# A change to a kernel

A Trainium2 kernel in raw Bass. Each change is traced through the code before it is run; then its result is given, and at the end why.

## The kernel

This version passes the check below. Lines that stand in the diff are not repeated here, as marked.

~~~python
from contextlib import ExitStack
import concourse.bass as bass
from concourse import mybir
F32 = mybir.dt.float32
F32R = mybir.dt.float32r
I32 = mybir.dt.int32
ALU = mybir.AluOpType
ACT = mybir.ActivationFunctionType
P = 128
BATCH, FIELDS, EMB = 2048, 40, 32
DENSE = 16
H1, H2 = 512, 256
TILES = BATCH // P
CHUNK = 2 * P
# ... lines 15 to 104 stand in the diff
        def psum(name, shape):
            return ctx.enter_context(nc.psum_tensor(name, shape, F32))
# ... lines 107 to 153 stand in the diff
        top3_done = sem("top3_done")
        y_ready = sem("y_ready")
        y_out = sem("y_out")
        block = ctx.enter_context(nc.Block())
        @block.sync
        def _(sp):
            def weights_of(s):
                if s >= STAGE:
                    sp.wait_ge(w_low, s - STAGE + 1)
# ... lines 163 to 209 stand in the diff
            def sources(t, g):
                q = GROUPS * t + g
# ... lines 212 to 305 stand in the diff
            def weights_high(s):
                act.wait_ge(w_in[s % STAGE], 64 * (s // STAGE + 1))
# ... lines 308 to 390 stand in the diff
            def weights_low(s):
                dve.wait_ge(w_high, s + 1)
# ... lines 393 to 442 stand in the diff
    import concourse.bacc as bacc
    from concourse.bass_utils import run_bass_kernel_spmd
    nc = bacc.Bacc("TRN2", target_bir_lowering=False, num_devices=1)
    arrays = {}
    def given(name, a):
        arrays[name] = np.ascontiguousarray(a)
        return nc.dram_tensor(name, a.shape, mybir.dt.from_np(a.dtype), kind="ExternalInput").ap()
# ... lines 450 to 467 stand in the diff
                    w1[row + n:112:28, -1] = w1_in[k]
# ... lines 469 to 477 stand in the diff
        given("b_top1_d", np.asarray(inputs["b_top1"]).reshape(O1, P).T),
        given("w_top2_d", np.asarray(inputs["W_top2"]).reshape(O1, P, H2).transpose(1, 0, 2)),
# ... lines 480 to 485 stand in the diff
    r = run_bass_kernel_spmd(nc, [arrays], core_ids=[0])
    return r.results[0]["y_d"].reshape(BATCH, 1)
~~~

## The check

Each version is built for the chip and then run in the instruction-level simulator with its race detector on. The run must end, and the outputs must be finite and agree with the reference within bounds. A version can fail by a data race, a semaphore race, a deadlock, NaN or inf, wrong values, a read of memory that it has not written, or a refusal by the build. The simulator fills memory that was never written with NaN and refuses most reads of bytes that still belong to an earlier tile. The race detector takes semaphore waits and drains, with what follows from them, as order. Queue order serves between TensorE's matmuls and transposes, except in the row-tile case below; on another engine it does not order a compute instruction's write after an earlier compute instruction's read, whatever the distance. It also counts as data races, when nothing orders them, two engines on one PSUM bank and 32-partition quadrant, reads included; two matmuls from different row tiles of one tiling mode into one bank and quadrant; and two Pool instructions in which different Q7 cores both read or both write the same 16 partitions, the cores being counted from each operand's start partition. A wait on an engine's compute instruction covers its earlier compute instructions. Most reads of SBUF or PSUM bytes last written under another tensor's name are refused, padding included.

## Change 1, to the kernel above

~~~diff
--- before.py
+++ after.py
@@ -15,90 +15,115 @@
 CHUNKS = BATCH // CHUNK
 O1, O2 = H1 // P, H2 // P
 BLOCK, SMALL = 16, 8
+HOT = (6, 23, 26, 30)
+HOTS = len(HOT)
+ORDER = [f for f in range(FIELDS) if f not in HOT] + list(HOT)
+GATHERED = FIELDS - HOTS
 GROUP = 8
-GROUPS = FIELDS // GROUP
+GROUPS = 5
 A1, A2, B1, B2, S1 = range(GROUPS)
+GROUP_SIZE = [GROUP, GROUP, GROUP, GROUP, SMALL - HOTS]
+RAWS, ETS = 6, 3
+QUARTER = 4
 V_A, V_B, V_S, V_ROW = 0, 24, 48, 60
+VOCAB, PART = 1000, 125
+PARTS = VOCAB // PART
+PAIRS = HOTS // 2
+HOT_RING = 3
 SLOTS = 25
+PIECES, A_BANKS = 2 * SLOTS, 3
 CLASSES = 7
 CLASS_OF = [s // 4 for s in range(24)] + [6]
 CLASS_END = [3, 7, 11, 15, 19, 23, 24]
-ROWS = [120, 128, 128, 120, 128, 128, 112]
+ROWS = [120, 128, 120, 128, 128, 128, 112]
 BUF_OF = [0, 1, 0, 1, 0, 1, 2]
-def slot_pieces(s):
-    k = CLASS_OF[s]
-    if k in (0, 3):
-        base, v = (0, V_A) if k == 0 else (BLOCK, V_B)
-        n = 8 if s % 4 < 2 else 7
-        out = []
-        for u in range(4):
-            j = 4 * (s % 4) + u
-            out.append((base + j, 256 * u, [base + (j + 1 + i) % BLOCK for i in range(n)]))
-        return out
-    if k in (1, 2):
-        first, base = BLOCK + 2 * (s - 4), 0
-    elif k == 4:
-        first, base = 2 * BLOCK + 2 * (s - 16), 0
-    elif k == 5:
-        first, base = 2 * BLOCK + 2 * (s - 20), BLOCK
-    else:
-        out = []
-        for j in range(SMALL):
-            n = 4 if j < 4 else 3
-            at = 128 * j if j < 4 else 512 + 96 * (j - 4)
-            out.append((2 * BLOCK + j, at, [2 * BLOCK + (j + 1 + i) % SMALL for i in range(n)]))
-        return out
-    return [(first + u, 512 * u, [base + i for i in range(BLOCK)]) for u in range(2)]
+OWN, CROSS = (0, 2), (1, 3, 4, 5)
+Z_BANKS = 2
+def sources_of_slot(s):
+    k, at = CLASS_OF[s], s % 4
+    if k in OWN:
+        base = 0 if k == 0 else BLOCK
+        n = 8 if at < 2 else 7
+        return [(base + 4 * at + u, 256 * u, [base + (4 * at + u + 1 + i) % BLOCK for i in range(n)]) for u in range(4)]
+    if k in CROSS:
+        first = {1: BLOCK, 3: BLOCK + GROUP, 4: 2 * BLOCK, 5: 2 * BLOCK}[k] + 2 * at
+        base = BLOCK if k == 5 else 0
+        return [(first + u, 512 * u, [base + i for i in range(BLOCK)]) for u in range(2)]
+    out = []
+    for j in range(SMALL):
+        n = 4 if j < 4 else 3
+        out.append((2 * BLOCK + j, 128 * j if j < 4 else 512 + 96 * (j - 4),
+                    [2 * BLOCK + (j + 1 + i) % SMALL for i in range(n)]))
+    return out
 def k_base(s):
     k, at = CLASS_OF[s], s % 4
-    if k in (0, 3) and at > 1:
+    if k in OWN and at > 1:
         return 64 + 28 * (at - 2)
     return 0 if k == 6 else 32 * at
-PIECES = [slot_pieces(s) for s in range(SLOTS)]
-W_WIDTH = [sum(EMB * len(x[2]) for x in PIECES[s]) for s in range(SLOTS)]
+SOURCES = [sources_of_slot(s) for s in range(SLOTS)]
+W_WIDTH = [sum(EMB * len(x[2]) for x in SOURCES[s]) for s in range(SLOTS)]
 W_AT = [sum(W_WIDTH[:s]) for s in range(SLOTS + 1)]
-assert len({frozenset((j, i)) for x in PIECES for j, _, met in x for i in met}) == FIELDS * (FIELDS - 1) // 2
+assert len({frozenset((j, i)) for x in SOURCES for j, _, met in x for i in met}) == FIELDS * (FIELDS - 1) // 2
 assert W_AT[SLOTS] == FIELDS * (FIELDS - 1) // 2 * EMB
-HI_AT = [-8, -6, -2, 2, 9]
-LO_AT = [-8, -6, -2, 2, 9]
-T_AT = [-7, -5, -1, 3, 10]
-COPY_AT = [-6, -4, 0, 4, 11]
-V_AT = [-5, -4, 2, 5, 12]
+HI_AT = [-9, -7, -2, 2, 8]
+T_AT = [-8, -6, -1, 3, 9]
+COPY_AT = [-7, -5, 0, 4, 10]
+V_AT = [-5, -4, -1, 3, 11]
 V_LAST = [19, 19, 23, 23, 24]
-ET_BUF = [0, 1, 2, 0, 3]
-ET_FROM = [0, 2, 4, 8, 16]
-ET_LAST = [15 - SLOTS, 3 - SLOTS, 13 - SLOTS, 1, 24 - SLOTS]
-Z_COPY_AT = [21, 29]
-R_AT = [[0, 0, 1, 1, 2, 2, 3, 3, 6, 6, 7, 7, 8, 8], [11, 11, 12, 12, 13, 13, 14, 14, 15, 15, 16, 16, 17, 17]]
-R_RELU_AT = [9, 18]
-T2_AT = [20, 20, 21, 21, 22, 22, 23, 23]
-T2_RELU_AT = 24
-T3_AT, Y_AT = 26, 27
-DENSE_AT = 18
+ET_FROM = [0, 2, 4, 10, 16]
+ET_LAST = [9 - SLOTS, 15 - SLOTS, 24 - SLOTS, 1, 3]
+HOT_AT = [[-23 + 3 * k for k in range(PARTS)], [1 + 2 * k for k in range(PARTS)]]
+HOT_FIRST = [-9 + k for k in range(PARTS)]
+HOT_COPY_AT = [0, 16]
+HOT_FROM = [18, 19]
+HOT_V_AT = 18
+HOT_V_COPY_AT = [19, SLOTS + 1]
+SUM_AT = [[end + 2 + i for i in range(4)] for end in CLASS_END[:6]] + [[29]]
+Z_COPY_AT = [9, 13, 17, 21, 25, 29, 30]
+R_AT = [[16, 17], [18, 19], [20, 21], [22, 23], [26, 27], [30, 31], [32, 33]]
+R_FIRST = [[26, 26], [27, 27], [28, 28], [29, 29], [30, 30], [31, 31], [32, 33]]
+R_RELU_AT = 34
+T2_AT = [35, 36]
+T2_RELU_AT = 37
+T3_AT, Y_AT = 38, 39
+DENSE_AT = 12
 W_AHEAD = 10
 STAGE = 3
 FIRST = -W_AHEAD - STAGE
 END = TILES * SLOTS
-LAST = END + Y_AT + 1
+LAST = END + Y_AT - SLOTS + 1
 def groups_at(n, at):
     return [(t, g) for g in range(GROUPS) for t in [(n - at[g]) // SLOTS]
             if (n - at[g]) % SLOTS == 0 and 0 <= t < TILES]
+def tile_at(n, at):
+    t, rest = divmod(n - at, SLOTS)
+    return t if rest == 0 and 0 <= t < TILES else None
+def hot_at(n):
+    out = []
+    for p in range(PAIRS):
+        for k in range(PARTS):
+            at = HOT_AT[p][k]
+            c, rest = divmod(n - at, 2 * SLOTS)
+            if rest == 0 and 0 < c < CHUNKS or c == 0 and rest == 0 and p:
+                out.append((c, p, k))
+            if p == 0 and n == HOT_FIRST[k]:
+                out.append((0, p, k))
+    return out
 def chunk_at(n, at):
     c, rest = divmod(n - at, 2 * SLOTS)
-    return c - 1 if rest == 0 and 1 <= c <= CHUNKS else None
+    return c if rest == 0 and 0 <= c < CHUNKS else None
 def sums_at(n):
     out = []
     for k in range(CLASSES):
-        end = CLASS_END[k]
-        slots = [end + 4] if k == 6 else [end + 2 + i for i in range(4)]
         count = 8 if k == 6 else EMB
-        for i, at in enumerate(slots):
-            t, rest = divmod(n - at, SLOTS)
-            if rest == 0 and 0 <= t < TILES:
-                out.append((t, k, range(count * i // len(slots), count * (i + 1) // len(slots)), count))
+        for i, at in enumerate(SUM_AT[k]):
+            if (t := tile_at(n, at)) is not None:
+                out.append((t, k, range(count * i // len(SUM_AT[k]), count * (i + 1) // len(SUM_AT[k])), count))
     return out
+def rows_gathered(q):
+    return 16 * sum(GROUP_SIZE[r % GROUPS] for r in range(q % RAWS, q + 1, RAWS))
 HELD_BEFORE = [4 - CLASSES, 5 - CLASSES, 0, 1, 2, 3, 6 - CLASSES]
-def build(nc, ids, tables, w, dense, w1, b1, w2, b2, w3, ident, out):
+def build(nc, ids, ids_hot, tables, w, dense, w1, b1, w2, b2, w3, ident, pick, rows, out):
     with ExitStack() as ctx:
         def sb(name, shape, dt=F32):
             return ctx.enter_context(nc.sbuf_tensor(name, shape, dt))
@@ -107,47 +132,69 @@
         def sem(name):
             return ctx.enter_context(nc.semaphore(name))
         w_sb = sb("w_sb", [P, W_AT[SLOTS]])
-        ids_sb = sb("ids_sb", [P, TILES, FIELDS], I32)
-        raw = sb("raw", [P, 2, FIELDS, EMB])
-        hl = sb("hl", [P, 2, GROUP, 2, EMB])
-        et = sb("et", [P, 4, GROUP, P])
+        ids_sb = sb("ids_sb", [P, 2, QUARTER, GATHERED], I32)
+        raw = sb("raw", [P, RAWS, GROUP, EMB])
+        hl = sb("hl", [P, GROUP, 2, EMB])
+        et = sb("et", [P, ETS, GROUP, P])
+        et_hot = sb("et_hot", [P, HOTS, CHUNK])
         vt = sb("vt", [P, EMB, V_ROW])
         prod = sb("prod", [P, 2, EMB, P])
         prod_s = sb("prod_s", [P, EMB, 28])
-        zt = sb("zt", [P, CLASSES, CHUNK])
+        zt = sb("zt", [P, CLASSES, P])
         w1_sb = sb("w1_sb", [P, CLASSES, H1])
         w2_sb = sb("w2_sb", [P, O1, H2])
         w3_sb = sb("w3_sb", [P, O2])
         b1_sb = sb("b1_sb", [P, O1])
         b2_sb = sb("b2_sb", [P, O2])
-        h1_sb = sb("h1_sb", [P, O1, CHUNK])
-        y_sb = sb("y_sb", [1, CHUNK])
-        h2_sb = sb("h2_sb", [P, O2, CHUNK])
+        h1_sb = sb("h1_sb", [P, O1, P])
+        h2_sb = sb("h2_sb", [P, O2, P])
+        y_sb = sb("y_sb", [1, P])
         id_sb = sb("id_sb", [P, P])
+        pick_sb = sb("pick_sb", [P, EMB])
+        table = sb("table", [P, HOTS, PARTS, 2, EMB])
+        hot_ids = sb("hot_ids", [P, 2, CHUNK], I32)
+        rows_sb = sb("rows_sb", [P, PARTS])
+        hot = sb("hot", [P, HOT_RING, 2, CHUNK])
         stage = [w1_sb[:].rearrange("p k o -> p (k o)")[:, 1024 * i:1024 * i + 1024] for i in range(STAGE)]
-        a_ps = psum("a_ps", [P, 2, 1024])
-        z_ps = psum("z_ps", [P, 2, 4, P])
+        table_in = prod[0:PART, 1].rearrange("p e k -> p (e k)")[:, 0:HOTS * PARTS * EMB] \
+            .rearrange("p (f k e) -> p f k e", f=HOTS, k=PARTS)
+        pick_in = prod[:, 1, EMB - 1, 0:EMB]
+        a_ps = psum("a_ps", [P, A_BANKS, 512])
+        z_ps = psum("z_ps", [P, Z_BANKS, 512])
         t_ps = psum("t_ps", [P, GROUP // 2, P])
-        h_ps = psum("h_ps", [P, 2, CHUNK])
+        o_ps = psum("o_ps", [P, 2, CHUNK])
+        h_ps = psum("h_ps", [P, O1, P])
         const_in = sem("const_in")
-        ids_in = sem("ids_in")
+        ids_in = [sem(f"ids_in{i}") for i in range(2)]
+        tables_in = sem("tables_in")
         top_in = sem("top_in")
         w_in = [sem(f"w_in{i}") for i in range(STAGE)]
         w_high = sem("w_high")
         w_low = sem("w_low")
-        gathered = [[sem(f"gathered{g}_{i}") for i in range(2)] for g in range(GROUPS)]
+        pick_ready = sem("pick_ready")
+        table_high = sem("table_high")
+        table_low = sem("table_low")
+        gathered = [sem(f"gathered{i}") for i in range(RAWS)]
         h_split = sem("h_split")
         l_split = sem("l_split")
         e_transposed = sem("e_transposed")
         e_copied = sem("e_copied")
-        et_in = [sem(f"et_in{g}") for g in range(GROUPS)]
+        et_in = [sem(f"et_in{i}") for i in range(ETS)]
         v_ready = sem("v_ready")
+        hot_ids_in = sem("hot_ids_in")
+        hot_distance = sem("hot_distance")
+        hot_ready = sem("hot_ready")
+        hot_read = sem("hot_read")
+        hot_copied = sem("hot_copied")
+        hot_in = [sem(f"hot_in{p}") for p in range(PAIRS)]
+        hot_v_done = sem("hot_v_done")
+        hot_v_ready = sem("hot_v_ready")
         a_ready = sem("a_ready")
         multiplied = sem("multiplied")
         z_summed = sem("z_summed")
         z_copied = sem("z_copied")
+        z_read = sem("z_read")
         dense_in = sem("dense_in")
-        round_done = sem("round_done")
         h1_ready = sem("h1_ready")
         top2_done = sem("top2_done")
         h2_ready = sem("h2_ready")
@@ -163,47 +210,73 @@
                 for r in range(4):
                     sp.dma_start(stage[s % STAGE][EMB * r:EMB * r + EMB, 0:W_WIDTH[s]],
                                  w[:, W_AT[s]:W_AT[s + 1]]).then_inc(w_in[s % STAGE], 16)
+            def ids_of(h):
+                if h >= 2:
+                    sp.wait_ge(v_ready, GROUPS * QUARTER * (h - 1))
+                sp.dma_start(ids_sb[:, h % 2], ids[:, QUARTER * h:QUARTER * h + QUARTER]).then_inc(ids_in[h % 2], 16)
+            def hot_ids_of(c, p):
+                if 2 * c + p:
+                    sp.wait_ge(hot_distance, PARTS * (2 * c + p))
+                sp.dma_start(hot_ids[0:PART], ids_hot[2 * p:2 * p + 2, CHUNK * c:CHUNK * c + CHUNK]
+                             .unsqueeze(0).broadcast_to([PART, 2, CHUNK])).then_inc(hot_ids_in, 16)
             def sources_of(t, g):
-                n = ET_BUF[g]
-                sp.wait_ge(e_copied, GROUPS * t + g + 1)
-                sp.dma_start(et[64:128, n, 0::2, :], et[0:64, n, 0::2, :]).then_inc(et_in[g], 16)
-                sp.dma_start(et[0:64, n, 1::2, :], et[64:128, n, 1::2, :]).then_inc(et_in[g], 16)
-            def dense_of(c):
-                if c:
-                    sp.wait_ge(round_done, 2 * c)
-                sp.dma_start(zt[112:128, CLASSES - 1, :], dense[:, CHUNK * c:CHUNK * c + CHUNK]).then_inc(dense_in, 16)
-            def result_of(c):
-                sp.wait_ge(y_ready, c + 1)
-                sp.dma_start(out[:, CHUNK * c:CHUNK * c + CHUNK], y_sb[:]).then_inc(y_out, 16)
-            sp.dma_start(ids_sb[:], ids).then_inc(ids_in, 16)
+                q, size = GROUPS * t + g, GROUP_SIZE[g]
+                n = q % ETS
+                sp.wait_ge(e_copied, q + 1)
+                sp.dma_start(et[64:128, n, 0:size:2, :], et[0:64, n, 0:size:2, :]).then_inc(et_in[n], 16)
+                sp.dma_start(et[0:64, n, 1:size:2, :], et[64:128, n, 1:size:2, :]).then_inc(et_in[n], 16)
+            def hot_sources_of(c, p):
+                sp.wait_ge(hot_copied, 2 * c + p + 1)
+                sp.dma_start(et_hot[64:128, 2 * p:2 * p + 2, :], et_hot[0:64, 2 * p:2 * p + 2, :]).then_inc(hot_in[p], 16)
+            def dense_of(t):
+                if t:
+                    sp.wait_ge(z_read, CLASSES * t)
+                sp.dma_start(zt[112:128, CLASSES - 1, :], dense[:, P * t:P * t + P]).then_inc(dense_in, 16)
+            def result_of(t):
+                sp.wait_ge(y_ready, t + 1)
+                sp.dma_start(out[:, P * t:P * t + P], y_sb[:]).then_inc(y_out, 16)
+            ids_of(0)
+            ids_of(1)
+            hot_ids_of(0, 0)
             for n in range(FIRST, LAST):
                 if 0 <= n - FIRST < SLOTS:
                     weights_of(n - FIRST)
-                if n == SLOTS:
+                if n == SLOTS - W_AHEAD + 1:
                     sp.wait_ge(w_low, SLOTS)
                     sp.dma_start(w1_sb[:], w1).then_inc(top_in, 16)
                     sp.dma_start(w2_sb[:], w2).then_inc(top_in, 16)
-                    dense_of(0)
+                for c, p, k in hot_at(n + 2):
+                    if k == PARTS - 1 and 2 * c + p + 1 < 2 * CHUNKS:
+                        hot_ids_of(c + p, 1 - p)
                 for t, g in groups_at(n, COPY_AT):
                     sources_of(t, g)
-                if (c := chunk_at(n, DENSE_AT)) is not None and c + 1 < CHUNKS:
-                    dense_of(c + 1)
-                if (c := chunk_at(n, Y_AT)) is not None:
-                    result_of(c)
-            sp.wait_ge(y_out, 16 * CHUNKS)
+                for p in range(PAIRS):
+                    if (c := chunk_at(n, HOT_COPY_AT[p])) is not None:
+                        hot_sources_of(c, p)
+                if (t := tile_at(n, DENSE_AT)) is not None:
+                    dense_of(t)
+                if (t := tile_at(n, Y_AT)) is not None:
+                    result_of(t)
+                if (t := tile_at(n, SLOTS - 1)) is not None and t % QUARTER == 0 and 0 < t < TILES - QUARTER:
+                    ids_of(t // QUARTER + 1)
+            sp.wait_ge(y_out, 16 * TILES)
         @block.gpsimd
         def _(pool):
-            pool.wait_ge(ids_in, 16)
             for t in range(TILES):
+                if t % QUARTER == 0:
+                    pool.wait_ge(ids_in[t // QUARTER % 2], 16 * (t // QUARTER // 2 + 1))
                 for g in range(GROUPS):
-                    if t >= 2:
-                        pool.wait_ge(l_split, GROUPS * (t - 2) + g + 1)
-                        pool.wait_ge(v_ready, GROUPS * (t - 2) + g + 1)
-                    for f in range(GROUP * g, GROUP * g + GROUP):
+                    q = GROUPS * t + g
+                    if q >= RAWS:
+                        pool.wait_ge(l_split, q - RAWS + 1)
+                        pool.wait_ge(v_ready, q - RAWS + 1)
+                    for i in range(GROUP_SIZE[g]):
+                        f = GROUP * g + i
                         pool.indirect_dma_start(
-                            out=raw[:, t % 2, f, :], out_offset=None, in_=tables[f],
-                            in_offset=bass.IndirectOffsetOnAxis(ap=ids_sb[:, t, f:f + 1], axis=0),
-                        ).then_inc(gathered[g][t % 2], 16)
+                            out=raw[:, q % RAWS, i, :], out_offset=None, in_=tables[f],
+                            in_offset=bass.IndirectOffsetOnAxis(
+                                ap=ids_sb[:, t // QUARTER % 2, t % QUARTER, f:f + 1], axis=0),
+                        ).then_inc(gathered[q % RAWS], 16)
         @block.tensor
         def _(pe):
             mm = nc.tensor.matmul
@@ -212,94 +285,131 @@
                 pe.wait_ge(l_split, q + 1)
                 if q:
                     pe.wait_ge(e_copied, q)
-                for u in range(GROUP // 2):
-                    pair = hl[:, q % 2, 2 * u:2 * u + 2].rearrange("p f s e -> p (f s e)")
+                for u in range(GROUP_SIZE[g] // 2):
+                    pair = hl[:, 2 * u:2 * u + 2].rearrange("p f s e -> p (f s e)")
                     last = nc.tensor.transpose(t_ps[:, u, :], pair, id_sb[:])
                 last.then_inc(e_transposed, 1)
-            def a_of(n):
-                t, s = divmod(n, SLOTS)
-                if n >= 2:
-                    pe.wait_ge(multiplied, n - 1)
-                if t == 0:
+            def hot_sources(c, p, k):
+                unit = PARTS * (2 * c + p) + k
+                if unit == 0:
+                    pe.wait_ge(table_low, 1)
+                if k == 0 and p:
+                    pe.wait_ge(hot_copied, 2 * c + 1)
+                elif k == 0 and c:
+                    pe.wait_ge(hot_v_ready, 2 * c)
+                pe.wait_ge(hot_ready, unit + 1)
+                for i in range(2):
+                    of = table[0:PART, 2 * p + i, k].rearrange("p s e -> p (s e)")
+                    last = mm(o_ps[0:64, i, :], of.bitcast(F32R),
+                              hot[0:PART, unit % HOT_RING, i, :].bitcast(F32R),
+                              start=k == 0 and i == 0, stop=k == PARTS - 1, skip_group_check=True)
+                last.then_inc(hot_read, 1)
+            def hot_values(c):
+                for p in range(PAIRS):
+                    pe.wait_ge(hot_in[p], 16 * (c + 1))
+                for h in range(2):
+                    for i in range(HOTS):
+                        last = mm(o_ps[:, 0, P * h + EMB * i:P * h + EMB * i + EMB],
+                                  et_hot[:, i, P * h:P * h + P].bitcast(F32R), pick_sb[:].bitcast(F32R),
+                                  start=h == 0 and i == 0, stop=True, skip_group_check=True)
+                last.then_inc(hot_v_done, 1)
+            def a_of(x):
+                (t, piece), bank = divmod(x, PIECES), x % A_BANKS
+                s, half = divmod(piece, 2)
+                if x >= A_BANKS:
+                    pe.wait_ge(multiplied, x - A_BANKS + 1)
+                if t == 0 and half == 0:
                     pe.wait_ge(w_low, s + 1)
-                for g in range(GROUPS):
-                    if ET_FROM[g] == s:
-                        pe.wait_ge(et_in[g], 32 * (t + 1))
-                        if g == S1:
-                            pe.wait_ge(et_in[B2], 32 * (t + 1))
+                if half == 0:
+                    for g in range(GROUPS):
+                        if ET_FROM[g] == s:
+                            q = GROUPS * t + g
+                            pe.wait_ge(et_in[q % ETS], 32 * (q // ETS + 1))
+                    for p in range(PAIRS):
+                        if HOT_FROM[p] == s and t % 2 == 0:
+                            pe.wait_ge(hot_in[p], 16 * (t // 2 + 1))
                 at = W_AT[s]
-                for j, column, met in PIECES[s]:
+                for j, column, met in SOURCES[s]:
                     width = EMB * len(met)
-                    last = mm(a_ps[:, n % 2, column:column + width],
-                              et[:, ET_BUF[j // GROUP], j % GROUP, :].bitcast(F32R),
-                              w_sb[:, at:at + width].bitcast(F32R), start=True, stop=True, skip_group_check=True)
+                    if column // 512 == half:
+                        if j < GATHERED:
+                            of = et[:, (GROUPS * t + j // GROUP) % ETS, j % GROUP, :]
+                        else:
+                            of = et_hot[:, j - GATHERED, P * (t % 2):P * (t % 2) + P]
+                        last = mm(a_ps[:, bank, column % 512:column % 512 + width], of.bitcast(F32R),
+                                  w_sb[:, at:at + width].bitcast(F32R), start=True, stop=True, skip_group_check=True)
                     at += width
                 last.then_inc(a_ready, 1)
             def sums_of(t, k, places, count):
-                bank, rows = k // 4, ROWS[k]
+                c, rows = CLASSES * t + k, ROWS[k]
                 if places[0] == 0:
-                    pe.wait_ge(multiplied, SLOTS * t + CLASS_END[k] + 1)
-                    if k % 4 == 0 and t:
-                        pe.wait_ge(z_copied, 2 * (t - 1) + bank + 1)
+                    pe.wait_ge(multiplied, PIECES * t + 2 * CLASS_END[k] + 2)
+                    if c >= Z_BANKS:
+                        pe.wait_ge(z_copied, c - Z_BANKS + 1)
                 for e in places:
                     if k == CLASSES - 1:
                         of = prod_s[:].rearrange("p e k -> p (e k)")[:, rows * e:rows * e + rows]
                     else:
                         of = prod[:, BUF_OF[k], e, 0:rows]
-                    last = mm(z_ps[0:rows, bank, k % 4, :], of, id_sb[:], is_transpose=True,
+                    last = mm(z_ps[0:rows, c % Z_BANKS, 0:P], of, id_sb[:], is_transpose=True,
                               start=e == 0, stop=e == count - 1, skip_group_check=True)
                 if places[-1] == count - 1:
                     last.then_inc(z_summed, 1)
-            def top1(c, r, unit):
-                k, o = divmod(unit, 2)
-                if unit == 0:
-                    pe.wait_ge(z_copied, 2 * (2 * c + 1) + 1)
-                    if r:
-                        pe.wait_ge(h1_ready, 2 * c + 1)
-                    elif c:
-                        pe.wait_ge(y_ready, c)
-                    else:
-                        pe.wait_ge(top_in, 16 * 5)
-                if k == 4 and o == 0:
-                    pe.wait_ge(z_copied, 2 * (2 * c + 1) + 2)
-                if k == CLASSES - 1 and o == 0:
-                    pe.wait_ge(dense_in, 16 * (c + 1))
+            def top1(t, k, half):
+                if half == 0:
+                    pe.wait_ge(z_copied, CLASSES * t + k + 1)
+                    if k == 0:
+                        if t:
+                            pe.wait_ge(y_ready, t)
+                        else:
+                            pe.wait_ge(top_in, 16 * 5)
+                    if k == CLASSES - 1:
+                        pe.wait_ge(dense_in, 16 * (t + 1))
                 rows = P if k == CLASSES - 1 else ROWS[k]
-                of = 2 * r + o
-                last = mm(h_ps[:, o, :], w1_sb[0:rows, k, P * of:P * of + P], zt[0:rows, k, :],
-                          start=unit == 0, stop=k == CLASSES - 1, skip_group_check=True)
-                if unit == 2 * CLASSES - 1:
-                    last.then_inc(round_done, 1)
-            def top2(c, unit):
-                k, o = divmod(unit, O2)
-                if unit == 0:
-                    pe.wait_ge(h1_ready, 2 * c + 2)
-                last = mm(h_ps[:, o, :], w2_sb[:, k, P * o:P * o + P], h1_sb[:, k, :],
-                          start=unit == 0, stop=k == O1 - 1, skip_group_check=True)
-                if unit == O1 * O2 - 1:
+                for o in (2 * half, 2 * half + 1):
+                    last = mm(h_ps[:, o, :], w1_sb[0:rows, k, P * o:P * o + P], zt[0:rows, k, :],
+                              start=k == 0 and o == 0, stop=k == CLASSES - 1, skip_group_check=True)
+                if half:
+                    last.then_inc(z_read, 1)
+            def top2(t, half):
+                if half == 0:
+                    pe.wait_ge(h1_ready, t + 1)
+                for k in (2 * half, 2 * half + 1):
+                    for o in range(O2):
+                        last = mm(h_ps[:, o, :], w2_sb[:, k, P * o:P * o + P], h1_sb[:, k, :],
+                                  start=k == 0 and o == 0, stop=k == O1 - 1, skip_group_check=True)
+                if half:
                     last.then_inc(top2_done, 1)
-            def top3(c):
-                pe.wait_ge(h2_ready, c + 1)
+            def top3(t):
+                pe.wait_ge(h2_ready, t + 1)
                 for k in range(O2):
                     last = mm(h_ps[0:1, 0, :], w3_sb[:, k:k + 1], h2_sb[:, k, :], start=k == 0, stop=k == O2 - 1)
                 last.then_inc(top3_done, 1)
-            pe.wait_ge(const_in, 16)
+            pe.wait_ge(const_in, 16 * 3)
+            pe.wait_ge(pick_ready, 1)
             for n in range(FIRST, LAST):
                 if 0 <= n < END:
-                    a_of(n)
+                    a_of(2 * n)
                 for t, k, places, count in sums_at(n):
                     sums_of(t, k, places, count)
                 for t, g in groups_at(n, T_AT):
                     sources(t, g)
-                for r in range(2):
-                    for unit in range(2 * CLASSES):
-                        if (c := chunk_at(n, R_AT[r][unit])) is not None:
-                            top1(c, r, unit)
-                for unit in range(O1 * O2):
-                    if (c := chunk_at(n, T2_AT[unit])) is not None:
-                        top2(c, unit)
-                if (c := chunk_at(n, T3_AT)) is not None:
-                    top3(c)
+                if 0 <= n < END:
+                    a_of(2 * n + 1)
+                for c, p, k in hot_at(n):
+                    hot_sources(c, p, k)
+                if (c := chunk_at(n, HOT_V_AT)) is not None:
+                    hot_values(c)
+                for k in range(CLASSES):
+                    for half in range(2):
+                        t = 0 if n == R_FIRST[k][half] else tile_at(n, R_AT[k][half]) or None
+                        if t is not None:
+                            top1(t, k, half)
+                for half in range(2):
+                    if (t := tile_at(n, T2_AT[half])) is not None:
+                        top2(t, half)
+                if (t := tile_at(n, T3_AT)) is not None:
+                    top3(t)
         @block.scalar
         def _(act):
             copy = nc.scalar.activation
@@ -308,83 +418,117 @@
                 copy(w_sb[:, W_AT[s]:W_AT[s + 1]].bitcast(F32R), stage[s % STAGE][:, 0:W_WIDTH[s]],
                      ACT.Copy).then_inc(w_high, 1)
             def split_high(t, g):
-                q = GROUPS * t + g
-                act.wait_ge(gathered[g][t % 2], 16 * GROUP * (t // 2 + 1))
-                if q >= 2:
-                    act.wait_ge(e_transposed, q - 1)
-                copy(hl[:, q % 2, :, 0, :].bitcast(F32R), raw[:, t % 2, GROUP * g:GROUP * g + GROUP, :],
-                     ACT.Copy).then_inc(h_split, 1)
+                q, size = GROUPS * t + g, GROUP_SIZE[g]
+                act.wait_ge(gathered[q % RAWS], rows_gathered(q))
+                if q:
+                    act.wait_ge(e_transposed, q)
+                copy(hl[:, 0:size, 0, :].bitcast(F32R), raw[:, q % RAWS, 0:size, :], ACT.Copy).then_inc(h_split, 1)
             def copy_sources(t, g):
-                q, n = GROUPS * t + g, ET_BUF[g]
+                q, half = GROUPS * t + g, GROUP_SIZE[g] // 2
+                n = q % ETS
                 act.wait_ge(e_transposed, q + 1)
                 if SLOTS * t + ET_LAST[g] >= 0:
-                    act.wait_ge(a_ready, SLOTS * t + ET_LAST[g] + 1)
-                copy(et[0:64, n, 0::2, :].bitcast(F32R), t_ps[0:64], ACT.Copy)
-                copy(et[64:128, n, 1::2, :].bitcast(F32R), t_ps[64:128], ACT.Copy).then_inc(e_copied, 1)
+                    act.wait_ge(a_ready, 2 * (SLOTS * t + ET_LAST[g] + 1))
+                copy(et[0:64, n, 0:2 * half:2, :].bitcast(F32R), t_ps[0:64, 0:half], ACT.Copy)
+                copy(et[64:128, n, 1:2 * half:2, :].bitcast(F32R), t_ps[64:128, 0:half], ACT.Copy).then_inc(e_copied, 1)
             def met_fields(t, g):
-                act.wait_ge(gathered[g][t % 2], 16 * GROUP * (t // 2 + 1))
+                q, size = GROUPS * t + g, GROUP_SIZE[g]
+                act.wait_ge(gathered[q % RAWS], rows_gathered(q))
                 if t:
-                    act.wait_ge(multiplied, SLOTS * (t - 1) + V_LAST[g] + 1)
-                of = raw[:, t % 2, GROUP * g:GROUP * g + GROUP, :].rearrange("p f e -> p e f")
+                    act.wait_ge(multiplied, 2 * (SLOTS * (t - 1) + V_LAST[g] + 1))
+                of = raw[:, q % RAWS, 0:size, :].rearrange("p f e -> p e f")
                 at = [V_A, V_A + GROUP, V_B, V_B + GROUP, V_S][g]
-                last = copy(vt[:, :, at:at + GROUP], of, ACT.Copy)
+                last = copy(vt[:, :, at:at + size], of, ACT.Copy)
                 if g in (A1, B1):
                     last = copy(vt[:, :, at + BLOCK:at + BLOCK + GROUP], of, ACT.Copy)
                 if g == S1:
                     last = copy(vt[:, :, at + SMALL:at + SMALL + 3], of[:, :, 0:3], ACT.Copy)
                 last.then_inc(v_ready, 1)
-            def copy_sums(t, bank):
-                act.wait_ge(z_summed, CLASSES * t + [4, 7][bank])
-                if t >= 2:
-                    act.wait_ge(round_done, 2 * (t // 2))
-                b = slice(P * (t % 2), P * (t % 2) + P)
-                if bank == 0:
-                    copy(zt[0:120, 0, b], z_ps[0:120, 0, 0, :], ACT.Copy)
-                    copy(zt[:, 1:3, b], z_ps[:, 0, 1:3, :], ACT.Copy)
-                    copy(zt[0:120, 3, b], z_ps[0:120, 0, 3, :], ACT.Copy).then_inc(z_copied, 1)
-                else:
-                    copy(zt[:, 4:6, b], z_ps[:, 1, 0:2, :], ACT.Copy)
-                    copy(zt[0:112, 6, b], z_ps[0:112, 1, 2, :], ACT.Copy).then_inc(z_copied, 1)
-            def relu1(c, r):
-                act.wait_ge(round_done, 2 * c + r + 1)
-                for o in range(2):
-                    of = 2 * r + o
-                    last = copy(h1_sb[:, of, :], h_ps[:, o, :], ACT.Relu, bias=b1_sb[:, of:of + 1])
+            def hot_distances(c, p, k):
+                unit = PARTS * (2 * c + p) + k
+                act.wait_ge(hot_ids_in, 16 * (2 * c + p + 1))
+                if unit == 0:
+                    act.wait_ge(const_in, 16 * 3)
+                if unit >= HOT_RING:
+                    act.wait_ge(hot_read, unit - HOT_RING + 1)
+                copy(hot[0:PART, unit % HOT_RING].bitcast(F32R), hot_ids[0:PART], ACT.Abs,
+                     bias=rows_sb[0:PART, k:k + 1]).then_inc(hot_distance, 1)
+            def hot_rows(c, p, k):
+                unit = PARTS * (2 * c + p) + k
+                act.wait_ge(hot_distance, unit + 1)
+                of = hot[0:PART, unit % HOT_RING]
+                copy(of.bitcast(F32R), of, ACT.Relu, bias=1.0, scale=-1.0).then_inc(hot_ready, 1)
+            def copy_hot(c, p):
+                act.wait_ge(hot_read, PARTS * (2 * c + p + 1))
+                if c:
+                    act.wait_ge(a_ready, PIECES * 2 * c)
+                copy(et_hot[0:64, 2 * p:2 * p + 2, :].bitcast(F32R), o_ps[0:64], ACT.Copy).then_inc(hot_copied, 1)
+            def hot_met(t):
+                act.wait_ge(hot_v_done, t // 2 + 1)
+                if t:
+                    act.wait_ge(multiplied, PIECES * t)
+                of = o_ps[:, 0, P * (t % 2):P * (t % 2) + P].rearrange("p (f e) -> p e f", f=HOTS)
+                copy(vt[:, :, V_S + SMALL - HOTS:V_S + SMALL], of, ACT.Copy).then_inc(hot_v_ready, 1)
+            def copy_sums(t, k):
+                c, rows = CLASSES * t + k, ROWS[k]
+                act.wait_ge(z_summed, c + 1)
+                if t:
+                    act.wait_ge(z_read, c - CLASSES + 1)
+                copy(zt[0:rows, k, :], z_ps[0:rows, c % Z_BANKS, 0:P], ACT.Copy).then_inc(z_copied, 1)
+            def relu1(t):
+                act.wait_ge(z_read, CLASSES * (t + 1))
+                for o in range(O1):
+                    last = copy(h1_sb[:, o, :], h_ps[:, o, :], ACT.Relu, bias=b1_sb[:, o:o + 1])
                 last.then_inc(h1_ready, 1)
-            def relu2(c):
-                act.wait_ge(top2_done, c + 1)
+            def relu2(t):
+                act.wait_ge(top2_done, t + 1)
                 for o in range(O2):
                     last = copy(h2_sb[:, o, :], h_ps[:, o, :], ACT.Relu, bias=b2_sb[:, o:o + 1])
                 last.then_inc(h2_ready, 1)
-            def result(c):
-                act.wait_ge(top3_done, c + 1)
-                if c:
-                    act.wait_ge(y_out, 16 * c)
+            def result(t):
+                act.wait_ge(top3_done, t + 1)
+                if t:
+                    act.wait_ge(y_out, 16 * t)
                 copy(y_sb[:], h_ps[0:1, 0, :], ACT.Copy).then_inc(y_ready, 1)
             act.dma_start(id_sb[:], ident).then_inc(const_in, 16)
+            act.dma_start(rows_sb[0:PART], rows).then_inc(const_in, 16)
+            act.dma_start(pick_in, pick).then_inc(const_in, 16)
+            for i in range(HOTS):
+                act.dma_start(table_in[:, i], tables[GATHERED + i].rearrange("(k p) e -> p k e", p=PART)).then_inc(tables_in, 16)
             act.dma_start(b1_sb[:], b1).then_inc(top_in, 16)
             act.dma_start(b2_sb[:], b2).then_inc(top_in, 16)
             act.dma_start(w3_sb[:], w3).then_inc(top_in, 16)
             for n in range(FIRST, LAST):
                 if 0 <= n + W_AHEAD < SLOTS:
                     weights_high(n + W_AHEAD)
+                if n == -W_AHEAD + 1:
+                    act.wait_ge(tables_in, 16 * HOTS)
+                    copy(table[0:PART, :, :, 0, :].bitcast(F32R), table_in, ACT.Copy).then_inc(table_high, 1)
+                for c, p, k in hot_at(n + 1):
+                    hot_rows(c, p, k)
                 for t, g in groups_at(n, HI_AT):
                     split_high(t, g)
                 for t, g in groups_at(n, COPY_AT):
                     copy_sources(t, g)
+                for p in range(PAIRS):
+                    if (c := chunk_at(n, HOT_COPY_AT[p])) is not None:
+                        copy_hot(c, p)
+                for k in range(CLASSES):
+                    if (t := tile_at(n, Z_COPY_AT[k])) is not None:
+                        copy_sums(t, k)
                 for t, g in groups_at(n, V_AT):
                     met_fields(t, g)
-                for bank in range(2):
-                    t, rest = divmod(n - Z_COPY_AT[bank], SLOTS)
-                    if rest == 0 and 0 <= t < TILES:
-                        copy_sums(t, bank)
-                for r in range(2):
-                    if (c := chunk_at(n, R_RELU_AT[r])) is not None:
-                        relu1(c, r)
-                if (c := chunk_at(n, T2_RELU_AT)) is not None:
-                    relu2(c)
-                if (c := chunk_at(n, Y_AT)) is not None:
-                    result(c)
+                for h in range(2):
+                    if (c := chunk_at(n, HOT_V_COPY_AT[h])) is not None:
+                        hot_met(2 * c + h)
+                if (t := tile_at(n, R_RELU_AT)) is not None:
+                    relu1(t)
+                if (t := tile_at(n, T2_RELU_AT)) is not None:
+                    relu2(t)
+                if (t := tile_at(n, Y_AT)) is not None:
+                    result(t)
+                for c, p, k in hot_at(n + 2):
+                    hot_distances(c, p, k)
         @block.vector
         def _(dve):
             tt = nc.vector.tensor_tensor
@@ -393,50 +537,59 @@
                 low = w_sb[64:128, W_AT[s]:W_AT[s + 1]]
                 tt(low.bitcast(F32R), stage[s % STAGE][64:128, 0:W_WIDTH[s]], low, ALU.subtract).then_inc(w_low, 1)
             def split_low(t, g):
-                q = GROUPS * t + g
+                q, size = GROUPS * t + g, GROUP_SIZE[g]
                 dve.wait_ge(h_split, q + 1)
-                tt(hl[:, q % 2, :, 1, :].bitcast(F32R), raw[:, t % 2, GROUP * g:GROUP * g + GROUP, :],
-                   hl[:, q % 2, :, 0, :], ALU.subtract).then_inc(l_split, 1)
+                tt(hl[:, 0:size, 1, :].bitcast(F32R), raw[:, q % RAWS, 0:size, :], hl[:, 0:size, 0, :],
+                   ALU.subtract).then_inc(l_split, 1)
             def windows(place, count, width):
                 of = vt[:, :, place:place + width]
                 step, offset = of.ap[0], of.offset
                 return bass.AP(of.tensor, offset, [list(step), [1, count], [V_ROW, EMB], [1, width]])
-            def multiply(n):
-                t, s = divmod(n, SLOTS)
+            def multiply(x):
+                t, piece = divmod(x, PIECES)
+                s, half = divmod(piece, 2)
                 k, at, column = CLASS_OF[s], s % 4, k_base(s)
-                dve.wait_ge(a_ready, n + 1)
-                if s == CLASS_END[k - 1] + 1 or s == 0:
-                    held = CLASSES * t + HELD_BEFORE[k] + 1
-                    if held > 0:
-                        dve.wait_ge(z_summed, held)
-                for g, first in ((A2, 0), (B2, 12), (S1, 24)):
-                    if s == first:
-                        dve.wait_ge(v_ready, GROUPS * t + g + 1)
-                a = a_ps[:, n % 2]
-                if k in (0, 3):
-                    width = 8 if at < 2 else 7
-                    place = (V_A if k == 0 else V_B) + 4 * at + 1
-                    last = tt(prod[:, BUF_OF[k], :, column:column + 4 * width].rearrange("p e (j i) -> p j e i", j=4),
-                              a.rearrange("p (j x) -> p j x", j=4)[:, :, 0:EMB * width]
-                              .rearrange("p j (e i) -> p j e i", e=EMB),
-                              windows(place, 4, width), ALU.mult)
-                elif k < 6:
-                    place = V_B if k == 5 else V_A
-                    last = tt(prod[:, BUF_OF[k], :, column:column + 32].rearrange("p e (j i) -> p j e i", j=2),
-                              a.rearrange("p (j e i) -> p j e i", j=2, e=EMB),
-                              vt[:, :, place:place + BLOCK].unsqueeze(1).broadcast_to([P, 2, EMB, BLOCK]), ALU.mult)
+                dve.wait_ge(a_ready, x + 1)
+                if half == 0:
+                    if s == 0 or k != CLASS_OF[s - 1]:
+                        held = CLASSES * t + HELD_BEFORE[k] + 1
+                        if held > 0:
+                            dve.wait_ge(z_summed, held)
+                    for g, first in ((A2, 0), (B2, 8), (S1, 24)):
+                        if s == first:
+                            dve.wait_ge(v_ready, GROUPS * t + g + 1)
+                    if k == CLASSES - 1:
+                        dve.wait_ge(hot_v_ready, t + 1)
+                a = a_ps[:, x % A_BANKS]
+                if k in CROSS:
+                    place, column = V_B if k == 5 else V_A, column + BLOCK * half
+                    tt(prod[:, BUF_OF[k], :, column:column + BLOCK], a.rearrange("p (e i) -> p e i", e=EMB),
+                       vt[:, :, place:place + BLOCK], ALU.mult).then_inc(multiplied, 1)
+                    return
+                if k in OWN:
+                    count, width = 2, 8 if at < 2 else 7
+                    place = (V_A if k == 0 else V_B) + 4 * at + 2 * half + 1
+                    to = prod[:, BUF_OF[k], :, column + 2 * width * half:column + 2 * width * (half + 1)]
+                    of = a.rearrange("p (j x) -> p j x", j=2)[:, :, 0:EMB * width]
                 else:
-                    tt(prod_s[:, :, 0:16].rearrange("p e (j i) -> p j e i", j=4),
-                       a[:, 0:512].rearrange("p (j e i) -> p j e i", j=4, e=EMB), windows(V_S + 1, 4, 4), ALU.mult)
-                    last = tt(prod_s[:, :, 16:28].rearrange("p e (j i) -> p j e i", j=4),
-                              a[:, 512:896].rearrange("p (j e i) -> p j e i", j=4, e=EMB), windows(V_S + 5, 4, 3), ALU.mult)
-                last.then_inc(multiplied, 1)
+                    count, width, place = 4, 4 - half, V_S + 4 * half + 1
+                    to = prod_s[:, :, 16 * half:16 * half + 4 * width]
+                    of = a[:, 0:4 * EMB * width].rearrange("p (j x) -> p j x", j=4)
+                tt(to.rearrange("p e (j i) -> p j e i", j=count), of.rearrange("p j (e i) -> p j e i", e=EMB),
+                   windows(place, count, width), ALU.mult).then_inc(multiplied, 1)
+            dve.wait_ge(const_in, 16 * 3)
+            nc.vector.tensor_copy(pick_sb[:].bitcast(F32R), pick_in).then_inc(pick_ready, 1)
             for n in range(FIRST, LAST):
                 if 0 <= n + W_AHEAD < SLOTS:
                     weights_low(n + W_AHEAD)
+                if n == -W_AHEAD + 1:
+                    dve.wait_ge(table_high, 1)
+                    tt(table[0:PART, :, :, 1, :].bitcast(F32R), table_in, table[0:PART, :, :, 0, :],
+                       ALU.subtract).then_inc(table_low, 1)
                 if 0 <= n < END:
-                    multiply(n)
-                for t, g in groups_at(n, LO_AT):
+                    multiply(2 * n)
+                    multiply(2 * n + 1)
+                for t, g in groups_at(n, HI_AT):
                     split_low(t, g)
 def kernel(**inputs):
     import numpy as np
@@ -450,18 +603,20 @@
     i_of, j_of = np.triu_indices(FIELDS, k=1)
     pair = -np.ones((FIELDS, FIELDS), np.int64)
     pair[i_of, j_of] = np.arange(len(i_of))
-    ids = np.asarray(inputs["ids"]).reshape(TILES, P, FIELDS).transpose(1, 0, 2)
+    ids_in = np.asarray(inputs["ids"])
+    ids = ids_in[:, ORDER[:GATHERED]].reshape(TILES, P, GATHERED).transpose(1, 0, 2)
     w_in = np.asarray(inputs["L0_rec_W"])
     w = np.zeros((EMB, W_AT[SLOTS]), w_in.dtype)
     w1_in = np.asarray(inputs["W_top1"])
     w1 = np.zeros((P, CLASSES, H1), w1_in.dtype)
     for s in range(SLOTS):
         at, row = W_AT[s], k_base(s)
-        for j, _, met in PIECES[s]:
+        for j, _, met in SOURCES[s]:
             block = w[:, at:at + EMB * len(met)].reshape(EMB, EMB, len(met))
             for n, i in enumerate(met):
-                k = pair[min(i, j), max(i, j)]
-                block[:, :, n] = w_in[k] if j < i else w_in[k].T
+                source, other = ORDER[j], ORDER[i]
+                k = pair[min(source, other), max(source, other)]
+                block[:, :, n] = w_in[k] if source < other else w_in[k].T
                 if CLASS_OF[s] < CLASSES - 1:
                     w1[row + n, CLASS_OF[s]] = w1_in[k]
                 else:
@@ -469,9 +624,12 @@
             w[:, at:at + EMB * len(met)] = block.reshape(EMB, -1)
             at, row = at + EMB * len(met), row + len(met)
     w1[112:128, -1] = w1_in[len(i_of):]
+    pick = np.zeros((P, EMB), np.float32)
+    pick[0:EMB] = pick[EMB:2 * EMB] = np.eye(EMB)
     args = [
         given("ids_d", ids),
-        [given(f"tbl_{f}_d", np.asarray(inputs[f"tbl_{f}"])) for f in range(FIELDS)],
+        given("ids_hot_d", ids_in[:, ORDER[GATHERED:]].T),
+        [given(f"tbl_{f}_d", np.asarray(inputs[f"tbl_{f}"])) for f in ORDER],
         given("w_d", w),
         given("dense_d", np.asarray(inputs["dense_ctx"]).T),
         given("w_top1_d", w1),
@@ -480,6 +638,8 @@
         given("b_top2_d", np.asarray(inputs["b_top2"]).reshape(O2, P).T),
         given("w_top3_d", np.asarray(inputs["W_top3"]).reshape(O2, P).T),
         given("ident_d", np.eye(P, dtype=np.float32)),
+        given("pick_d", pick),
+        given("rows_d", -(np.arange(PARTS)[None, :] * PART + np.arange(PART)[:, None]).astype(np.float32)),
     ]
     y = nc.dram_tensor("y_d", (1, BATCH), F32, kind="ExternalOutput").ap()
     build(nc, *args, y)
~~~

### Trace

1. The diff, hunk by hunk.
- Constants: four `HOT` fields leave the gather (`GATHERED` = 36); rings `RAWS` = 6, `ETS` = 3, `HOT_RING` = 3, `A_BANKS` = 3; 50 pieces per tile; new slot tables; `rows_gathered`.
- Buffers: `ids_sb`, `raw`, `hl`, `et`, `zt`, `h1_sb`, `h2_sb`, `y_sb` shrink; new `et_hot`, `pick_sb`, `table`, `hot_ids`, `rows_sb`, `hot`; `table_in` and `pick_in` are views of `prod[:, 1]`; PSUM gains `o_ps`; new `hot_*`, `table_*`, `z_read`, `pick_ready` semaphores.
- Sync: `ids_of`, `hot_ids_of`, `hot_sources_of`; per-tile dense and result; the `w1_sb` load moves to slot 16.
- Pool: gathers into `raw[:, q % 6]`.
- PE: `hot_sources`, `hot_values`, `a_of` per half, per-tile top layers.
- ACT: `hot_distances`, `hot_rows`, `copy_hot`, `hot_met`, per-class `copy_sums`.
- DVE: `multiply` per half, `pick_sb` copy, `table` low part.
- Host: `ORDER`, `pick`, `rows_d`, `ids_hot_d`.

2. Space. PSUM: `a_ps` 3 banks, `z_ps` 2, `t_ps` 1, `o_ps` 1, `h_ps` 1, total 8. SBUF bytes per partition: `w_sb` 99840, `ids_sb` 1152, `raw` 6144, `hl` 2048, `et` 12288, `et_hot` 4096, `vt` 7680, `prod` 32768, `prod_s` 3584, `zt` 3584, `w1_sb` 14336, `w2_sb` 4096, `w3_sb`/`b1_sb`/`b2_sb` 32, `h1_sb` 2048, `h2_sb` 1024, `y_sb` 512, `id_sb` 512, `pick_sb` 128, `table` 8192, `hot_ids` 2048, `rows_sb` 32, `hot` 6144: 212288. The Trainium skill, page "SBUF — State Buffer", gives about 208 KiB usable, 212992 bytes. That leaves a few hundred bytes. Padding three tiny tensors to 32 bytes costs 64, so it fits narrowly.

3. Who writes `et_hot` before its readers? `copy_hot` writes `et_hot[0:64, 2p:2p+2]` from `o_ps[0:64]` (hi rows 0..31, lo rows 32..63). The DMA copies 0:64 to 64:128 after `hot_copied`. `a_of` waits `hot_in[p]` at s = 18, 19 on even tiles. Class 4 (s 16..19) has first = 32 + 2·at, so s = 18 uses j = 36, 37 and s = 19 uses 38, 39. Pair and slot agree. All 128 partitions are written.

4. Rewrite of `et_hot` for chunk c. `copy_hot` waits `a_ready` ≥ 100c, every piece of chunk c−1, which also follows `hot_values(c-1)` on PE and the `hot_in` waits. At slot 50c, PE's `a_of(100c-1)` lies in slot 50c−1, so it is already issued. No cycle there.

5. `o_ps` is shared by `hot_sources`, `copy_hot`, `hot_values` and `hot_met`. Chunk 0: pair 0 units at slots −9..−2, copy at 0; pair 1 at 1, 3, .., 15, first unit waits `hot_copied` ≥ 1; copy at 16; `hot_values` at 18 waits `hot_in[1]`, which follows `hot_copied` 2. `hot_met(0)` at 19, `hot_met(1)` at 26. Chunk 1 pair 0 starts at 50−23 = 27 and waits `hot_v_ready` ≥ 2, raised at ACT slot 26. Ordered at each handover. Accumulation: `start` only at k = 0, i = 0 clears the bank on quadrants 0, 1; i = 1 then overwrites on clear bits. `hot_values` clears all four quadrants once and writes disjoint columns.

6. Is the ring `hot` safe? `hot_distances(unit)` at ACT slot n−2 waits `hot_read` ≥ unit−2, the unit three earlier, issued on PE at slot n−3 or before. `hot_rows` waits `hot_distance` for its own-engine read. Unit 16 (PE slot 27): distance at ACT 25, rows at ACT 26, ahead of `hot_met(1)`; none needs PE slot 27. `hot_ids`: at SP slot n with k = 7 in `hot_at(n + 2)`, `hot_ids_of(c + p, 1 - p)` waits `hot_distance` ≥ 8(2c+p), all earlier readers. One DMA is in flight on `hot_ids_in` at a time.

7. `hot_met(t)` writes `vt[:, :, 52:56]`. Readers: class 6 only, windows from 49 (to 55) and from 53 (to 58). It waits `multiplied` ≥ 50t, and `multiply` at s = 24 waits `hot_v_ready` ≥ t+1. For t = 1 at ACT slot 26, piece 49 needs only `hot_met(0)`, `v_ready` 5 (slot 11) and PE slot 24. `met_fields` S1 writes 48:52 and 56:59, so 48..58 is covered.

8. `table_in` and `pick_in` alias `prod[:, 1]`: elements 0..1023 and 3968..3999, disjoint, written and read under the name `prod`. The first overwrite is class 1, s = 4, on DVE. DVE's own reads (`tensor_copy`, the `table` subtract) need semaphore order. `multiply` waits `a_ready`; PE waited `pick_ready` at its start and `table_low` at slot −9, before any `a_of`. `table_low` follows `table_high`, covering ACT's read. The chain holds.

9. Single `hl` buffer. `split_high(q)` waits `e_transposed` ≥ q; transpose q−1 waited `l_split` ≥ q, so DVE's reads precede too. Cycle test: PE T slots −8, −6, −1, 3, 9; HI slots −9, −7, −2, 2, 8; each HI follows the previous T. For t = 1, HI at 16 follows T at 9.

10. `et` ring, q % 3. q = 3 (B2, t = 0) reuses A1's buffer; A1 fields 0..7 are sources at s = 0, 1; `ET_LAST` 1 waits `a_ready` ≥ 4. q = 4 reuses A2 (s = 2, 3): 3. q = 5 reuses B1 (sources s 4..7 and 8, 9): 9. q = 6 reuses B2 (s 10..15): 15, copied at slot 20. q = 7 reuses S1 (last at 24): copy at slot 25 waits ≥ 50, needed at s = 4. `et_in[n]` counts 32 per use. Consistent.

11. `raw` ring and `gathered`. Pool waits `l_split` and `v_ready` ≥ q−5 before reuse, so one group is in flight per semaphore; `rows_gathered(10)` = 16(4+8). `v_ready` order: V slots −5, −4, −1, 3, 11, then 20. B1 of t = 1 at slot 24 waits `multiplied` ≥ 48, slot 23's pieces: reachable. `ids_of(2)` at slot 124 waits `v_ready` ≥ 20, which follows tile 3's gathers; tile 8 needs it near slot 190.

12. `z_ps`, `zt`, `h_ps`. Sum slots: 5–8, 9–12, .., 25–28, 29; copies at 9, .., 29, 30. Next tile's class 0 starts at 30 and waits `z_copied` for class 5 (slot 29); class 1 at 34 waits class 6. Issue order keeps `z_summed` monotone. `copy_sums(1, 0)` at 34 waits `z_read` ≥ 1 (slot 26 for tile 0). `copy_sums(t, 6)` at 55 waits tile 0 class 6 (33). `top1(1, 0)` at 41 waits `y_ready` ≥ 1 (39). `h1_sb` rewrite follows `z_read`, after the earlier `top2`. `dense_of(1)` at 37 waits `z_read` ≥ 7. `tile_at(...) or None` drops tile 0 only.

13. `w1_sb` load at slot 16 waits `w_low` ≥ 25, after all `stage` reads. Held classes: `BUF_OF` alternates, class 2 at s = 8 waits class 0's sums ending at PE slot 8, between `a_of(16)` and `a_of(17)`; those need only pieces ≤ 7. Class 0 of tile 1 waits class 4 (slots 21–24). No cycle.

14. Operands: `Abs` of int32 ids with bias −row, then `Relu(1 − d)`, gives an exact one-hot for ids below 1000; the vocabulary sizes are not printed. The float immediate `bias=1.0` and the in-place float32r write depend on the builder; the Trainium skill, page "ScalarE: Activation LUTs", allows immediate biases.

15. No certain fault appears. The remaining risks are the narrow SBUF margin and the new operand forms, both build refusals. The riskiest new access is the overwrite of `table_in` in `prod`, closed by `pe.wait_ge(table_low, 1)` ahead of the first `a_ready`. The forecast is a pass.

Verdict before the run: it passes the check (chance of passing: 66 in 100).

### Result

The version passed the check. It also gave the right result on a Trainium2 chip.

## Why change 1 passed

A near version deadlocked:

~~~text
DeadlockException: Deadlock detected!
simulate(): machine quiescent with 21 timeline(s) still parked — deadlock:
  Core 0: ACT waits for PE, PE waits for SP, SP waits for ACT.
  Core 0: ACT is stuck at I-9840 (Activation, kernel.py:423): e_transposed (Sem121) 
~~~

From that version to this one:

~~~diff
--- before.py
+++ after.py
@@ -81,5 +81,6 @@
 SUM_AT = [[end + 2 + i for i in range(4)] for end in CLASS_END[:6]] + [[29]]
 Z_COPY_AT = [9, 13, 17, 21, 25, 29, 30]
-R_AT = [16, 18, 20, 22, 26, 30, 32]
+R_AT = [[16, 17], [18, 19], [20, 21], [22, 23], [26, 27], [30, 31], [32, 33]]
+R_FIRST = [[26, 26], [27, 27], [28, 28], [29, 29], [30, 30], [31, 31], [32, 33]]
 R_RELU_AT = 34
 T2_AT = [35, 36]
@@ -241,5 +242,5 @@
                 if 0 <= n - FIRST < SLOTS:
                     weights_of(n - FIRST)
-                if n == SLOTS:
+                if n == SLOTS - W_AHEAD + 1:
                     sp.wait_ge(w_low, SLOTS)
                     sp.dma_start(w1_sb[:], w1).then_inc(top_in, 16)
@@ -402,5 +403,6 @@
                 for k in range(CLASSES):
                     for half in range(2):
-                        if (t := tile_at(n, R_AT[k] + half)) is not None:
+                        t = 0 if n == R_FIRST[k][half] else tile_at(n, R_AT[k][half]) or None
+                        if t is not None:
                             top1(t, k, half)
                 for half in range(2):
~~~

The weakest place was the first `top1`, which waits `pe.wait_ge(top_in, 16 * 5)`. Two of those five loads are issued by SP. The rule comes from the code: each engine runs its waits in slot order, so SP must reach that load without needing PE work queued behind `top1`.

The near version ran `top1(0, 0, 0)` at PE slot 16 and loaded `w1_sb` at `n == SLOTS`, slot 25.
- PE stopped on `top_in` at slot 16, before `sources(1, 0)` at slot 17, so `e_transposed` stayed at 5.
- ACT at slot 18 needed 6 in `split_high(1, 1)`, which comes before `copy_sources(1, 0)`. Line 423 of the near version is line 425 of this one, the `copy(hl[:, 0:size, 0, :]...)` of `split_high`, so this is I-9840 stuck on `e_transposed`.
- SP at slot 18 waited `e_copied` ≥ 6 in `sources_of(1, 0)`, short of slot 25.

This is the message's cycle: ACT waits for PE, PE waits for SP, SP waits for ACT.

The passing version cuts the cycle in two places. `n == SLOTS - W_AHEAD + 1` issues the load at slot 16, ahead of SP's slot-18 wait. Its `w_low` ≥ 25 comes from DVE slot 14, after the last read of `stage`, which aliases `w1_sb`. `R_FIRST` moves tile 0's `top1` to slots 26 to 33. By the code either edit alone breaks this cycle (not run).

The trace in hindsight. One count in step 6 is misstated: with the c and p of the call `hot_ids_of(c + p, 1 - p)` the wait is `hot_distance` ≥ 8(2c+p+1), and 8(2c+p) holds only for the function's own arguments. Its conclusion, that all earlier readers are covered, stands. The other steps hold when recounted. No single step decided the pass; it rested on steps 3 to 13 together, and step 2's 212288 bytes hold.

The real risk was only brushed. Step 13 checked the slot-16 load against the `stage` reads, and step 12 used slot 26 for tile 0. Neither step set the `top_in` wait against SP's waits ahead of the load. Step 15 named the `table_in` overwrite as riskiest instead.

Step 14 rested on table sizes that are left out and on builder behaviour. The pass and the chip run settle the narrow SBUF margin, the immediate `bias=1.0` and the in-place float32r write.

To carry over. When a slot schedule moves a consumer or the DMA that feeds it, list every wait the issuing engine meets before that DMA, and check that none depends on work queued behind the consumer's wait. Check the first tile separately, because one-time loads such as the weights arrive there.
